# A change to a kernel

A Trainium2 kernel in raw Bass. Each change is traced through the code before it is run; then its result is given, and at the end why.

## The inputs

From the reference program:

~~~python
kernel_name = 'mk_lm_tower_d2_tok_ids512_r4_41dcf4'
~~~

The reference program's inputs, by name, type and shape:

~~~text
x: int32 [8, 512]
L0_tok_w: float32 [50257, 128]
L0_attn_in_proj_w: float32 [512, 128]
L0_attn_conv_fwd_w: float32 [256, 1, 7]
L0_attn_conv_fwd_b: float32 [256]
L0_attn_proj_fwd_w: float32 [256, 256]
L0_attn_proj_fwd_b: float32 [256]
L0_attn_conv_bwd_w: float32 [256, 1, 7]
L0_attn_conv_bwd_b: float32 [256]
L0_attn_proj_bwd_w: float32 [256, 256]
L0_attn_proj_bwd_b: float32 [256]
L0_attn_diag_weight: float32 [256]
L0_attn_gate_scale: float32 [1]
L0_attn_out_proj_w: float32 [128, 256]
L0_attn_ln_g: float32 [128]
L0_attn_ln_b: float32 [128]
L0_ffn_Ws: float32 [128, 8]
L0_ffn_bs: float32 [8]
L0_ffn_W1: float32 [8, 128, 512]
L0_ffn_b1: float32 [8, 512]
L0_ffn_W2: float32 [8, 512, 128]
L0_ffn_b2: float32 [8, 128]
L1_attn_in_proj_w: float32 [772, 128]
L1_attn_conv_w: float32 [512, 1, 4]
L1_attn_conv_b: float32 [512]
L1_attn_dt_bias: float32 [4]
L1_attn_A_log: float32 [4]
L1_attn_D_skip: float32 [4]
L1_attn_norm_w: float32 [256]
L1_attn_ssm_out_w: float32 [128, 256]
L1_attn_fuse_w: float32 [128, 256]
L1_attn_fuse_b: float32 [128]
L1_ffn_gate_w: float32 [128, 8]
L1_ffn_gate_b: float32 [8]
L1_ffn_w1: float32 [8, 128, 256]
L1_ffn_b1: float32 [8, 256]
L1_ffn_w2: float32 [8, 256, 128]
L1_ffn_b2: float32 [8, 128]
~~~

## The kernel

This version passes the check below. Parts that the changes do not touch are left out, as marked.

~~~python
from contextlib import ExitStack
import numpy as np
import concourse.bass as bass
from concourse import mybir
F32 = mybir.dt.float32
I32 = mybir.dt.int32
ALU = mybir.AluOpType
ACT = mybir.ActivationFunctionType
AX = mybir.AxisListType.X
P = 128
D = 128
NSEQ = 8
T = 512
NT = T // P
VOCAB = 50257
EPS = 1e-5
DI = 256
HB = DI // P
TAPS = 7
PAD = TAPS
XW = PAD + T + PAD
E = 8
F0 = 512
F1 = 256
CH = 512
CB = CH // P
MT = 4
NH = 4
# ... lines 29 to 35 stand in the diff
        return ctx.enter_context(nc.sbuf_tensor(stage + name, shape, dt))
    def pb(name):
        return ctx.enter_context(nc.psum_tensor(stage + name, [P, 512], F32))
    def sem(name):
        return ctx.enter_context(nc.semaphore(stage + name))
    return sb, pb, sem
def slabs(eng, step):
    with eng.Fori(0, PAIRS - 1) as i:
        step(2 * i, 0, False)
        step(2 * i + 1, 1, False)
    step(NSEQ - 2, 0, False)
    step(NSEQ - 1, 1, True)
class Steps:
    def __init__(self, eng, sem, per, ahead=0):
        self.eng, self.sem, self.per, self.ahead = eng, sem, per, ahead
        self.n = 0
        self.base = 0
    def slab(self, s):
        self.n, self.base = 0, self.per * s + self.ahead
    def mark(self, ins):
        ins.then_inc(self.sem, 1)
# ... lines 57 to 69 left out
def expert_loads(w, k, n):
# ... lines 71 to 77 left out
    for g in range(f // P):
        loads.append((all_w2[:, :, D * g:D * (g + 1)], w2[:, P * g:P * (g + 1), :].rearrange("e p d -> p e d")))
        loads.append((all_b1[:, :, g], b1.rearrange("e (g p) -> p g e", p=P)[:, g]))
    for j in range(NT):
        loads.append((all_b2[P // NT * j:P // NT * (j + 1)], b2.partition_broadcast(P // NT)))
    assert len(loads) == EXPERT_LOADS[n]
    return loads
def sorted_tiles(picks):
    return GROUPS * (picks * NSEQ * NT // GROUPS + E - 1)
def build(nc, w, out):
    rows_in = nc.dram_tensor("rows_in", (sorted_tiles(2) * P, D), F32, kind="Internal").ap()
    rows_out = nc.dram_tensor("rows_out", (sorted_tiles(2) * P, D), F32, kind="Internal").ap()
    with ExitStack() as ctx:
        sb, pb, sem = parts(nc, ctx)
        k = {}
        k["h"] = sb("h", [P, NSEQ * NT, D])
# ... lines 94 to 96 left out
            k[name] = sb("mask_" + name, [P, P])
        k["mhalf"] = sb("minus_half", [P, 2 * NT])
        k["eps"] = sb("eps", [P, 2 * NT])
        k["held"] = sem("held")
        k["inv_di"] = sb("inv_di", [P, 2 * NT])
        k["rank"] = sb("rank", [P, E])
        k["z_w"] = sb("z_w", [P, DI])
        k["dt_w"] = sb("dt_w", [P, NH])
        k["xbc_w"] = sb("xbc_w", [P, CH])
        k["mtap"] = sb("mtap", [P, CB, MT])
        k["conv_b"] = sb("conv_b", [P, CB])
        k["dt_b"] = sb("dt_b", [P, NH])
        k["a_neg"] = sb("a_neg", [P, NH])
        k["skip"] = sb("skip", [P, HB, P])
        k["fuse_w"] = sb("fuse_w", [P, HB, 2, D])
        k["fuse_b"] = sb("fuse_b", [P, D])
        k["moe0_in"] = sem("moe0_in")
# ... lines 114 to 120 stand in the diff
            k["zeros"] = sb0("zeros", [P, D])
            k["xz_w"] = sb0("xz_w", [P, 2 * DI])
            k["tap"] = sb0("tap", [P, 2, HB, TAPS])
            k["proj_w"] = sb0("proj_w", [P, 2, HB, DI])
            k["tap_b"] = sb0("tap_b", [P, 2 * HB])
            k["diag"] = sb0("diag", [P, HB])
            k["out_w"] = sb0("out_w", [P, HB, D])
            k["ln_g"] = sb0("ln_g", [P, D])
            k["ln_b"] = sb0("ln_b", [P, D])
            expert_tensors(k, sb0, 0, F0)
            setup(nc, w, k)
            attention0(nc, w, k, expert_loads(w, k, 0), rows_in)
            sorted_mixture(nc, k, 0, F0, 1, rows_in, rows_out)
        with ExitStack() as half:
            sb1, _, _ = parts(nc, half)
# ... lines 136 to 146 stand in the diff
        xz_nat = sb("xz_nat", [P, 4, D])
        proj_nat = sb("proj_nat", [P, 2, HB, DI])
        conv_bias = sb("conv_bias", [P, 2, HB])
        proj_bias = sb("proj_bias", [P, 2 * HB])
        gate_scale = sb("gate_scale", [P, 1])
        out_nat = sb("out_nat", [P, DI])
        in_nat = sb("in_nat", [P, 6, D])
        dt_nat = sb("dt_nat", [NH, D])
        a_log = sb("a_log", [P, NH])
        a_exp = sb("a_exp", [P, NH])
        skip_col = sb("skip_col", [P, HB])
        norm_col = sb("norm_col", [P, HB])
        ssm_nat = sb("ssm_nat", [P, DI])
# ... lines 160 to 172 stand in the diff
            (proj_nat[:, 0], w["L0_attn_proj_fwd_w"].rearrange("(g p) c -> p g c", p=P)),
            (proj_nat[:, 1], w["L0_attn_proj_bwd_w"].rearrange("(g p) c -> p g c", p=P)),
            (k["tap"][:, 0], w["L0_attn_conv_fwd_w"].rearrange("(g p) o k -> p g (o k)", p=P)),
            (k["tap"][:, 1], w["L0_attn_conv_bwd_w"].rearrange("(g p) o k -> p g (o k)", p=P)),
            (out_nat[:], w["L0_attn_out_proj_w"]),
            (in_nat[:], w["L1_attn_in_proj_w"][0:6 * P].rearrange("(g p) d -> p g d", p=P)),
            (dt_nat[:], w["L1_attn_in_proj_w"][6 * P:6 * P + NH]),
            (k["mtap"][:], w["L1_attn_conv_w"].rearrange("(g p) o k -> p g (o k)", p=P)),
            (ssm_nat[:], w["L1_attn_ssm_out_w"]),
            (fuse_nat[:], w["L1_attn_fuse_w"].rearrange("o (g m) -> o g m", g=2)),
        ]
        small = [
            (gate_scale[:], row(w["L0_attn_gate_scale"])),
            (k["ln_g"][:], row(w["L0_attn_ln_g"])), (k["ln_b"][:], row(w["L0_attn_ln_b"])),
            (k["dt_b"][:], row(w["L1_attn_dt_bias"])), (a_log[:], row(w["L1_attn_A_log"])),
# ... lines 188 to 205 stand in the diff
        def _(sp):
            with nc.allow_non_contiguous_dma("bias columns"):
                sp.dma_start(k["ids"][:], w["x"].rearrange("s (j p) -> p (s j)", p=P)).then_inc(ids_in, 16)
                for dst, src in early + small:
                    sp.dma_start(dst, src).then_inc(weights_in, 16)
        @block.gpsimd
        def _(pool):
            for name in ("zeros", "ident", "ones", "le", "lt", "ge", "gt"):
                nc.gpsimd.memset(k[name][:], 0.0 if name in ("zeros", "ident") else 1.0).then_inc(consts, 1)
            nc.gpsimd.memset(k["mhalf"][:], -0.5).then_inc(consts, 1)
            nc.gpsimd.memset(k["eps"][:], EPS).then_inc(consts, 1)
            nc.gpsimd.memset(k["inv_di"][:], 1.0 / DI).then_inc(consts, 1)
            for e in range(E):
                nc.gpsimd.memset(k["rank"][:, e:e + 1], float(E - e)).then_inc(consts, 1)
            pool.wait_ge(consts, 10 + E)
            for name, cmp, cm, step, fill in (("ident", ALU.not_equal, 1, -1, 1.0), ("le", ALU.is_ge, -1, 1, 0.0),
                                              ("lt", ALU.is_gt, -1, 1, 0.0), ("ge", ALU.is_ge, 1, -1, 0.0),
                                              ("gt", ALU.is_gt, 1, -1, 0.0)):
# ... lines 224 to 231 stand in the diff
            pe.wait_ge(consts, n_consts)
            pe.wait_ge(weights_in, 16 * n_weights)
            g = [0]
            def group(work):
                if g[0] >= 8:
                    pe.wait_ge(group_used, g[0] - 7)
                last = work(bank[g[0] % 8])
                last.then_inc(group_ready, 1)
                g[0] += 1
            def transposes(sources):
                def work(b):
                    for n, src in enumerate(sources):
                        rows = src.shape[0]
                        last = nc.tensor.transpose(b[:, P * n:P * n + rows], src, k["ident"][0:rows, 0:rows])
                    return last
                return work
            group(transposes([xz_nat[:, n, :] for n in range(4)]))
# ... lines 249 to 252 left out
            group(transposes([in_nat[:, 2 + b, :] for b in range(CB)]))
            pe.wait_ge(group_used, 3)
            def bias_products(b):
                for d in range(2):
                    for o in range(HB):
                        for c in range(HB):
                            last = nc.tensor.matmul(b[:, HB * d + o:HB * d + o + 1],
                                                    k["proj_w"][:, d, c, P * o:P * (o + 1)], conv_bias[:, d, c:c + 1],
# ... lines 261 to 271 left out
        def _(act):
            act.wait_ge(weights_in, 16 * n_weights)
# ... lines 274 to 290 left out
            for n in range(2 * HB):
                last = nc.scalar.activation(k["tap_b"][:, n:n + 1], bank[g[0] % 8][:, n:n + 1], ACT.Identity,
                                            bias=proj_bias[:, n:n + 1])
# ... lines 294 to 296 left out
            for c in range(HB):
                last = nc.scalar.activation(k["fuse_w"][:, c].rearrange("p g d -> p (g d)"),
                                            bank[g[0] % 8][:, 2 * D * c:2 * D * (c + 1)], ACT.Copy,
                                            scale=norm_col[:, c:c + 1])
            last.then_inc(group_used, 1)
        @block.vector
        def _(dve):
            dve.wait_ge(weights_in, 16 * n_weights)
            dve.wait_ge(consts, n_consts)
            for c in range(HB):
                nc.vector.tensor_scalar(k["skip"][:, c, :], k["ident"][:], skip_col[:, c:c + 1], None, ALU.mult)
            dve.wait_ge(exp_ready, 1)
            nc.vector.tensor_scalar(k["a_neg"][:], a_exp[:], -1.0, None, ALU.mult)
# ... lines 310 to 318 left out
def stat_steps(nc, k, st, f, src, var_ready):
# ... lines 320 to 322 left out
    nc.vector.sem_inc(k["held"], 1)
# ... lines 324 to 327 left out
def normalise(nc, k, st, f, s, u, var_ready, rstd_ready, xn_ready):
    stat_steps(nc, k, st, f, k["h"][:, bass.ds(NT * s, NT), :], var_ready)
    nc.vector.wait_ge(rstd_ready, s + 1)
    for j in range(NT):
        tile = k["h"][:, bass.ds(NT * s + j, 1), :].rearrange("p a d -> p (a d)")
        last = nc.vector.tensor_scalar(f["xn"][u][:, j, :], tile, f["mv"][:, j, 0:1], f["rstd"][:, j:j + 1],
                                       ALU.subtract, ALU.mult)
    last.then_inc(xn_ready, 1)
def rstd_steps(nc, pool, f, k, var_ready, var_eps, rstd_ready, n):
    pool.wait_ge(var_ready, n)
    nc.gpsimd.tensor_tensor(f["var"][:], f["var"][:], k["eps"][:, 0:NT], ALU.add).then_inc(var_eps, 1)
    pool.wait_ge(var_eps, n)
    nc.gpsimd.tensor_tensor(f["rstd"][:], f["var"][:], k["mhalf"][:, 0:NT], ALU.pow).then_inc(rstd_ready, 1)
def attention0(nc, w, k, loads, rows_in):
    with ExitStack() as ctx:
        sb, pb, sem = parts(nc, ctx, "a_")
# ... lines 344 to 346 left out
        xp = [sb(f"xp{u}", [P, HB, XW]) for u in range(2)]
        conved = [sb(f"conved{u}", [P, 2, HB, T]) for u in range(2)]
        RING = 8
# ... lines 350 to 363 left out
        prod_ready, sum_ready, fwd_ready = sem("prod"), sem("sum"), sem("fwd")
# ... lines 365 to 371 left out
        UNIT = 1 + TAPS - 2
        SUMS = TAPS - 1
        def steps(eng, step):
# ... lines 375 to 377 left out
            step(NSEQ - 2, 0, 1)
            step(NSEQ - 1, 1, 0)
        def span(d, t):
            at = t if d == 0 else 2 * PAD - t
            return slice(at, at + T)
        @block.sync
        def _(sp):
            n_rows = sorted_tiles(2)
            sp.dma_start(rows_in.rearrange("(p n) d -> p n d", n=n_rows),
                         k["zeros"][:].unsqueeze(1).broadcast_to([P, n_rows, D])).then_inc(k["blank"], 16)
            with nc.allow_non_contiguous_dma("bias columns"):
                for dst, src in loads:
                    sp.dma_start(dst, src).then_inc(k["moe0_in"], 16)
        @block.vector
        def _(dve):
            dve.sem_inc(y_ready, 1)
            dve.sem_inc(out_used, 1)
            for u in range(2):
                nc.vector.memset(xp[u][:, :, 0:PAD], 0.0).then_inc(edges, 1)
                nc.vector.memset(xp[u][:, :, PAD + T:XW], 0.0).then_inc(edges, 1)
# ... lines 398 to 404 stand in the diff
            def scale(s, u):
                dve.wait_ge(rstd_ready, s + 1)
                for j in range(NT):
                    tile = h[:, bass.ds(NT * s + j, 1), :].rearrange("p a d -> p (a d)")
# ... lines 409 to 437 stand in the diff
                if left == 2:
                    stats(s + 2)
                if left:
                    conv(s + 1, 1 - u, 0, range(TAPS))
                if left == 2:
                    scale(s + 2, u)
                for g in range(HB):
                    dve.wait_ge(silu_ready, 4 * s + 4 + g)
                    a = st.mark(nc.vector.tensor_tensor(both[:, g, :], mix[:, g, :], mix[:, 2 + g, :], ALU.add))
                    st.need(a)
                    b = st.mark(nc.vector.scalar_tensor_tensor(both_d[:, g, :], xp[u][:, g, PAD:PAD + T],
                                                               k["diag"][:, g:g + 1], both[:, g, :],
                                                               ALU.mult, ALU.add))
                    dve.wait_ge(front_used, FRONT * s + 4 + g)
                    st.need(b)
                    nc.vector.tensor_tensor(y[:, g, :], both_d[:, g, :], gate[u][:, g, :], ALU.mult).then_inc(y_ready, 1)
                if left:
                    conv(s + 1, 1 - u, 1, range(TAPS))
                dve.wait_ge(out_ready, s + 1)
                res = bank[7][:].rearrange("p (j d) -> p j d", d=D)
                stat_steps(nc, k, st, f2, res, var2_ready)
                dve.wait_ge(rstd2_ready, s + 1)
                for j in range(NT):
                    n = st.mark(nc.vector.tensor_scalar(nrm[:, j, :], res[:, j, :], f2["mv"][:, j, 0:1],
                                                        f2["rstd"][:, j:j + 1], ALU.subtract, ALU.mult))
                st.need(n)
                n = st.mark(nc.vector.tensor_tensor(nrm_g[:], nrm[:],
                                                    k["ln_g"][:].unsqueeze(1).broadcast_to([P, NT, D]), ALU.mult))
                st.need(n)
                n = st.mark(nc.vector.tensor_tensor(nrm_b[:], nrm_g[:],
                                                    k["ln_b"][:].unsqueeze(1).broadcast_to([P, NT, D]), ALU.add))
                st.need(n)
                hs = h[:, bass.ds(NT * s, NT), :]
                nc.vector.tensor_tensor(hs, hs, nrm_b[:], ALU.add).then_inc(out_used, 1)
                if left == 2:
                    st.end()
            steps(dve, step)
        @block.gpsimd
        def _(pool):
            def sums(s, u, g):
                out = conved[u][:, 1, g, :]
                for t in range(1, TAPS):
                    n = TAPS * g + t
                    pool.wait_ge(prod_ready, HB * TAPS * s + n + 1)
                    if t == 1:
                        first = prod[(n - 1) % RING][:]
                    else:
                        first = out
                        pool.wait_ge(sum_ready, HB * SUMS * s + SUMS * g + t - 1)
# ... lines 487 to 495 stand in the diff
                if left:
                    for g in range(HB):
                        sums(s + 1, 1 - u, g)
                rstd_steps(nc, pool, f2, k, var2_ready, var2_eps, rstd2_ready, s + 1)
            steps(pool, step)
        @block.tensor
        def _(pe):
            pe.wait_ge(edges, 6)
            def front(s, u):
                x = f["xf"][u][:, PAD:PAD + T]
                pe.wait_ge(xn_ready, s + 1)
                for j in range(NT):
                    last = nc.tensor.transpose(bank[6][:, P * j:P * (j + 1)], f["xn"][u][:, j, :], k["ident"][:])
                last.then_inc(front_ready, 1)
                pe.wait_ge(front_used, FRONT * s + 1)
                for g in range(HB):
                    nc.tensor.matmul(FRONT_BANK[1 + g][:], k["xz_w"][:, P * g:P * (g + 1)], x,
# ... lines 513 to 520 left out
            def step(s, u, left):
                pe.wait_ge(silu_ready, 4 * s + 1)
                for d in range(2):
                    if d == 0:
                        pe.wait_ge(fwd_ready, HB * (s + 1))
                    else:
                        pe.wait_ge(sum_ready, HB * SUMS * (s + 1))
                    for g in range(HB):
                        for c in range(HB):
                            last = nc.tensor.matmul(bank[2 * d + g][:], k["proj_w"][:, d, c, P * g:P * (g + 1)],
                                                    conved[u][:, d, c, :], start=(c == 0), stop=(c == HB - 1))
# ... lines 532 to 546 left out
        def _(act):
            act.wait_ge(edges, 6)
            act.sem_inc(silu_ready, 1)
            def take(s, n):
                act.wait_ge(front_ready, FRONT * s + n + 1)
                return FRONT_BANK[n][:]
            def front_x(s, u):
                nc.scalar.activation(f["xf"][u][:, PAD:PAD + T], take(s, 0), ACT.Copy).then_inc(front_used, 1)
                for g in range(HB):
                    nc.scalar.activation(xp[u][:, g, PAD:PAD + T], take(s, 1 + g), ACT.Copy).then_inc(front_used, 1)
            def front_z(s, u):
                for g in range(HB):
                    nc.scalar.activation(gate[u][:, g, :], take(s, 3 + g), ACT.Silu).then_inc(front_used, 1)
            def products(s, u, numbers, first=False):
                for n in numbers:
                    g, t = n // TAPS, n % TAPS
                    if n >= RING or not first:
                        before = n - RING
                        sums = SUMS * (before // TAPS) + max(before % TAPS, 1)
                        act.wait_ge(sum_ready, HB * SUMS * s + sums)
                    nc.scalar.activation(prod[n % RING][:], xp[u][:, g, span(1, t)], ACT.Copy,
                                         scale=k["tap"][:, 1, g, t:t + 1]).then_inc(prod_ready, 1)
            ALL = HB * TAPS
# ... lines 570 to 576 stand in the diff
                if left:
                    act.wait_ge(sum_ready, HB * SUMS * (s + 1))
                    act.wait_ge(front_used, FRONT * (s + 2))
                act.wait_ge(y_ready, 2 * s + 1)
                turn = 0
                for d in range(2):
                    for g in range(HB):
                        if left:
                            products(s + 1, 1 - u, range(turn, turn + 2), first=True)
                            turn += 2
                        lo, hi = (1, T) if d == 0 else (0, T - 1)
                        act.wait_ge(proj_ready, 4 * s + 2 * d + g + 1)
                        nc.scalar.activation(mix[:, 2 * d + g, lo:hi], bank[2 * d + g][:, lo:hi], ACT.Silu,
                                             bias=k["tap_b"][:, 2 * d + g:2 * d + g + 1]).then_inc(silu_ready, 1)
                if left:
                    products(s + 1, 1 - u, range(turn, ALL), first=True)
                if left == 2:
# ... lines 594 to 598 left out
def attention1(nc, k, loads):
    with ExitStack() as ctx:
        sb, pb, sem = parts(nc, ctx, "c_")
# ... lines 602 to 606 left out
        xbc = sb("xbc", [P, CB, REACH + T + REACH])
        centre = [sb(f"centre{i}", [P, T]) for i in range(2)]
        prod = [sb(f"prod{b}", [P, 1 + (2 - b) * REACH, T]) for b in range(HB)]
        act_x = [sb(f"act_x{u}", [P, 2, CB, T]) for u in range(2)]
# ... lines 611 to 645 left out
        prod_ready, conv_sum = [sem(f"prod_ready{b}") for b in range(HB)], sem("conv_sum")
        sums_ready, dec_ready, conv_ready, silu_ready = sem("sums"), sem("dec"), sem("conv"), sem("silu")
# ... lines 648 to 660 left out
        CONVED = 1 + 2 * (CB - HB)
        def block_step(blk):
            return 1 if blk == 0 else 2 + blk
        def span(t, d):
            at = t if d == 0 else 2 * REACH - t
            return slice(at, at + T)
        def chunk(c):
            return c % 2, c // 2 if c % 2 == 0 else NT - 1 - c // 2
        SUMS = (("gt", "le"), ("lt", "ge"))
# ... lines 670 to 673 left out
        def per_head(t):
            return t.unsqueeze(2).broadcast_to([P, NH, HD])
        def steps(eng, step):
# ... lines 677 to 679 left out
            step(NSEQ - 2, 0, 1)
            step(NSEQ - 1, 1, 0)
# ... lines 682 to 687 left out
        def _(dve):
            dve.sem_inc(out_used, 1)
# ... lines 690 to 695 left out
            CONV = (CB - HB) * (1 + 2 * (MT - 2)) + MT - 2
            AHEAD = 2 * (2 * NT + 2 + CONV)
            st = Steps(dve, dve_step, AHEAD // 2 + C + 1, ahead=AHEAD)
# ... lines 699 to 702 left out
            def scale(s, u):
                dve.wait_ge(rstd_ready, s + 1)
                for j in range(NT):
                    tile = h[:, bass.ds(NT * s + j, 1), :].rearrange("p a d -> p (a d)")
                    last = nc.vector.tensor_scalar(f["xn"][u][:, j, :], tile, f["mv"][:, j, 0:1],
                                                   f["rstd"][:, j:j + 1], ALU.subtract, ALU.mult)
                last.then_inc(xn_ready, 1)
            def dt_in(s):
                dve.wait_ge(front_used, FRONT * s + 3)
                n = st.mark(nc.vector.tensor_tensor(dt_x[:], dt_raw[:],
                                                    k["dt_b"][:].unsqueeze(1).broadcast_to([P, NT, NH]), ALU.add))
                st.need(n)
                nc.vector.scalar_tensor_tensor(dt_n[:], dt_x[:], -1.0, dt_x[:], ALU.mult, ALU.min).then_inc(dtx_ready, 1)
            def dt_out(s, u):
                dve.wait_ge(sp_ready, s + 1)
                n = st.mark(nc.vector.scalar_tensor_tensor(dt[u][:], dt_x[:], 0.0, dt_l[:], ALU.max, ALU.add))
                st.need(n)
                nc.vector.tensor_tensor(da[u][:], dt[u][:], k["a_neg"][:].unsqueeze(1).broadcast_to([P, NT, NH]),
                                        ALU.mult).then_inc(da_ready, 1)
            def block1(s, u, first=False):
                if not first:
                    dve.wait_ge(conv_sum, ADDS * s)
                dve.wait_ge(front_used, FRONT * s + block_step(1) + 1)
                for n, (t, d) in enumerate([(REACH, 0)] + SUMMED[1]):
                    nc.vector.tensor_scalar(prod[1][:, n, :], xbc[:, 1, span(t, d)], tap_of(1, t), None,
                                            ALU.mult).then_inc(prod_ready[1], 1)
                to, acc = act_x[u][:, 1, 1, :], prod[1][:, 0, :]
                dve.wait_ge(prod_ready[1], MT * s + 1)
                for t in range(REACH - 1, -1, -1):
                    if t < REACH - 1:
                        st.need(st.n)
                    ins = nc.vector.scalar_tensor_tensor(to, xbc[:, 1, span(t, 1)], tap_of(1, t), acc,
                                                         ALU.mult, ALU.add)
                    acc = to
                    if t > 0:
                        st.mark(ins)
                    else:
                        ins.then_inc(conv_ready, 1)
            def conv(s, u, blk):
                dve.wait_ge(front_used, FRONT * s + block_step(blk) + 1)
                mid = centre[blk % 2]
                n = st.mark(nc.vector.tensor_scalar(mid[:], xbc[:, blk, REACH:REACH + T], tap_of(blk, REACH), None,
                                                    ALU.mult))
                acc, done = [mid[:], mid[:]], [n, n]
                for t, d in TERMS:
                    st.need(done[d])
                    ins = nc.vector.scalar_tensor_tensor(act_x[u][:, d, blk, :], xbc[:, blk, span(t, d)],
                                                         tap_of(blk, t), acc[d], ALU.mult, ALU.add)
                    if t > 0:
                        done[d] = st.mark(ins)
                    else:
                        ins.then_inc(conv_ready, 1)
                    acc[d] = act_x[u][:, d, blk, :]
            def own_dve(s, u, c):
                d, j = chunk(c)
                dve.wait_ge(own_ready, C * s + c + 1)
                nc.vector.tensor_tensor(heads(xdt[:, c, :]), heads(OWN[c % 2][:, 0:DI]),
                                        per_head(dt[u][:, j, :]), ALU.mult).then_inc(xdt_ready, 1)
                nc.vector.tensor_tensor(cb[c % 2][:], OWN[c % 2][:, DI + P:DI + 2 * P],
                                        k[SUMS[d][1]][:], ALU.mult).then_inc(cb_ready, 1)
            def mix(s, c):
                dve.wait_ge(decay_ready, C * s + c + 1)
                dve.wait_ge(cb_ready, C * s + c + 1)
                nc.vector.tensor_tensor(mixer[:, c], decay[c % 2][:],
                                        cb[c % 2][:].unsqueeze(1).broadcast_to([P, NH, P]),
                                        ALU.mult).then_inc(mixer_ready, 1)
            def own(s, u, c, first=False):
                if c >= 2 or not first:
# ... lines 771 to 774 left out
            def recur(s, u, c):
                d, j = chunk(c)
                dve.wait_ge(y_ready, C * s + c + 1)
                if c >= 2:
                    n = st.mark(nc.vector.tensor_tensor(heads(y_off[d][:]), heads(Y[d][:, DI:2 * DI]),
                                                        per_head(dec[u][:, OUT[d], j, :]), ALU.mult))
                    st.need(n)
                    nc.vector.tensor_tensor(y_sum[d][:], Y[d][:, 0:DI], y_off[d][:], ALU.add).then_inc(y_used, 1)
                    dve.wait_ge(y_used, C * s + c + 1)
                    nc.vector.tensor_tensor(y[:, c, :], y_sum[d][:], zs[u][:, j, :], ALU.mult).then_inc(y2_ready, 1)
                else:
                    n = st.mark(nc.vector.tensor_copy(y_sum[d][:], Y[d][:, 0:DI]))
                    st.need(n)
                    dve.sem_inc(y_used, 1)
                    nc.vector.tensor_tensor(y[:, c, :], y_sum[d][:], zs[u][:, j, :], ALU.mult).then_inc(y2_ready, 1)
# ... lines 790 to 792 left out
                elif c < CS:
                    dve.wait_ge(st_ready, CS * s + c + 1)
                    dve.wait_ge(sd_ready, (CS - 2) * s + c - 1)
                    nc.vector.tensor_tensor(state[d][:], state_d[d][:], ST[d][:, 0:DI], ALU.add).then_inc(st_used, 1)
            st.n, st.base = 0, 0
            for s in range(2):
                stats(s)
                scale(s, s)
                block1(s, s, first=s == 0)
                dt_in(s)
                conv(s, s, 2)
                dt_out(s, s)
                conv(s, s, 3)
                if s == 0:
                    for c in range(C):
                        own(0, 0, c, first=True)
                    mix(0, C - 1)
            assert st.n == AHEAD, (st.n, AHEAD)
            def norm(s, half):
                dve.wait_ge(rr_ready, 2 * s + half + 1)
                for c in range(NT * half, NT * (half + 1)):
                    nc.vector.tensor_scalar(yn[:, c, :], y[:, c, :], rr[:, c:c + 1], None, ALU.mult).then_inc(yn_ready, 1)
            def step(s, u, left):
# ... lines 816 to 833 left out
                if left == 2:
                    block1(s + 2, u)
                    dt_in(s + 2)
                    conv(s + 2, u, 2)
                    dt_out(s + 2, u)
                dve.wait_ge(out_ready, NT * s + NT + 2)
                n = st.mark(nc.vector.tensor_tensor(o[:], OUT_BANK[:].rearrange("p (j d) -> p j d", d=D),
                                                    k["fuse_b"][:].unsqueeze(1).broadcast_to([P, NT, D]), ALU.add))
                st.need(n)
                hs = h[:, bass.ds(NT * s, NT), :]
                nc.vector.tensor_tensor(hs, hs, o[:], ALU.add).then_inc(out_used, 1)
                if left == 2:
                    conv(s + 2, u, 3)
# ... lines 847 to 850 left out
        def _(pool):
            def seg(s, u, c, first=False):
                d, j = chunk(c)
                if c >= 2 or not first:
                    pool.wait_ge(seg_ready, C * s + c - 1)
                nc.gpsimd.tensor_tensor(seg_in[c % 2][:], k[SUMS[d][1]][:].unsqueeze(1).broadcast_to([P, NH, P]),
                                        da[u][:, j, :].unsqueeze(2).broadcast_to([P, NH, P]),
                                        ALU.mult).then_inc(seg_in_ready, 1)
            def into_state(s, u, c):
                d, j = chunk(c)
                pool.wait_ge(xdt_ready, C * s + c + 1)
                nc.gpsimd.tensor_tensor(heads(xdd[:, c, :]), heads(xdt[:, c, :]), per_head(dec[u][:, INTO[d], j, :]),
                                        ALU.mult).then_inc(xdd_ready, 1)
            def conv_sums(s, u, blk):
                terms = SUMMED[blk]
                for i, (t, d) in enumerate(terms):
                    pool.wait_ge(prod_ready[blk], (1 + len(terms)) * s + i + 2)
# ... lines 868 to 871 left out
                    nc.gpsimd.tensor_tensor(to, prod[blk][:, 0, :] if i < chain else to, prod[blk][:, 1 + i, :],
                                            ALU.add).then_inc(conv_sum, 1)
            def rms(s, half):
                cols = slice(NT * half, NT * (half + 1))
                pool.wait_ge(ss_ready, C * s + NT * (half + 1))
                nc.gpsimd.tensor_tensor(ms[:, cols], ss[:, cols], k["inv_di"][:, cols], ALU.mult).then_inc(ms_step, 1)
                pool.wait_ge(ms_step, 4 * s + 2 * half + 1)
                nc.gpsimd.tensor_tensor(mse[:, cols], ms[:, cols], k["eps"][:, cols], ALU.add).then_inc(ms_step, 1)
                pool.wait_ge(ms_step, 4 * s + 2 * half + 2)
                nc.gpsimd.tensor_tensor(rr[:, cols], mse[:, cols], k["mhalf"][:, cols], ALU.pow).then_inc(rr_ready, 1)
            for s in range(2):
# ... lines 883 to 885 left out
                if s == 0:
                    pool.wait_ge(da_ready, 1)
                    pool.wait_ge(dec_ready, 1)
                    for c in range(C):
                        seg(0, 0, c, first=True)
                        if 1 <= c <= CS:
                            into_state(0, 0, c - 1)
            def step(s, u, left):
                if left:
                    pool.wait_ge(da_ready, s + 2)
                for c in range(C):
# ... lines 897 to 899 left out
                    if 2 <= r < CS:
                        d, j = chunk(r)
                        pool.wait_ge(st_used, CS * s + r - 1)
                        nc.gpsimd.tensor_tensor(heads(state_d[d][:]), heads(state[d][:]),
                                                per_head(dec[u][:, TOTAL, j, :]), ALU.mult).then_inc(sd_ready, 1)
# ... lines 905 to 918 left out
        def _(pe):
            pe.wait_ge(edges, 6)
            pe.sem_inc(out_ready, 2)
# ... lines 922 to 925 left out
            def front_tokens(s, u, first=False):
                if not first:
# ... lines 928 to 933 left out
            def front_products(s, u, first=False):
                x = f["xf"][u]
                pe.wait_ge(front_used, FRONT * s + 1)
                for n in range(1, 2 + CB):
                    if not first and n <= 3:
# ... lines 939 to 956 left out
            def front(s, u, first=False):
                front_tokens(s, u, first)
                front_products(s, u, first)
# ... lines 960 to 968 left out
            def own(s, u, c):
# ... lines 970 to 981 left out
                elif c == 0:
                    pe.wait_ge(dec_ready, s + 1)
                pe.wait_ge(seg_in_ready, C * s + c + 1)
                nc.tensor.matmul(SEG[c % 2][:], k[SUMS[d][0]][:], seg_in[c % 2][:].rearrange("p h l -> p (h l)"),
# ... lines 986 to 1011 left out
            front(0, 0, first=True)
            dt_sums(0, 0)
            pe.wait_ge(silu_ready, 2 * CB)
# ... lines 1015 to 1018 left out
            def step(s, u, left):
# ... lines 1020 to 1023 left out
                for c in range(C):
                    if c + LEAD < C:
                        recur(s, u, c + LEAD)
                    if left:
                        if c == 0:
                            pe.wait_ge(silu_ready, 2 * CB * (s + 2))
# ... lines 1030 to 1060 left out
        def _(act):
            act.wait_ge(edges, 6)
            act.sem_inc(yt_used, 1)
            def own(s, c, first=False):
# ... lines 1065 to 1067 left out
                if c >= 2 or not first:
# ... lines 1069 to 1078 left out
            def products(s, numbers):
                act.wait_ge(front_used, FRONT * s + 2)
                for n in numbers:
                    t, d = (REACH, 0) if n == 0 else TERMS[n - 1]
                    nc.scalar.activation(prod[0][:, n, :], xbc[:, 0, span(t, d)], ACT.Copy,
                                         scale=k["mtap"][:, 0, t:t + 1]).then_inc(prod_ready[0], 1)
            def front_tokens(s, u):
                nc.scalar.activation(f["xf"][u][:, PAD:PAD + T], take(s, 0)[:], ACT.Copy).then_inc(front_used, 1)
            def front(s, u, between=lambda j: None):
# ... lines 1088 to 1091 left out
                products(s, range(3))
                into_sbuf(s, 2)
                between(0)
                products(s, range(3, 5))
                into_sbuf(s, 3)
                between(1)
                products(s, range(5, 7))
# ... lines 1099 to 1109 left out
            def silu(s, u, blk):
                for d in range(2):
                    if blk == 0:
                        act.wait_ge(conv_sum, ADDS * s + len(TERMS) - 1 + d)
                    elif (blk, d) == (1, 0):
# ... lines 1115 to 1117 left out
                    nc.scalar.activation(act_x[u][:, d, blk, :], act_x[u][:, d, blk, :], ACT.Silu,
                                         bias=k["conv_b"][:, blk:blk + 1]).then_inc(silu_ready, 1)
# ... lines 1120 to 1124 left out
            for s in range(2):
# ... lines 1126 to 1131 left out
                if s == 0:
                    for c in range(C):
                        own(0, c, first=True)
# ... lines 1135 to 1162 left out
def sorted_mixture(nc, k, n, width, picks, rows_in, rows_out, out=None):
    with ExitStack() as ctx:
        sb, pb, sem = parts(nc, ctx, f"s{n}_")
        G = width // P
        NTT = NSEQ * NT
        NA = picks * NTT
        GT = NTT // GROUPS
        GA = picks * GT
        TILES = sorted_tiles(picks)
        GTILES = TILES // GROUPS
        RING = 4
        LAG = 3
        rows_in, rows_out = rows_in[0:P * TILES, :], rows_out[0:P * TILES, :]
        GS = NSEQ // GROUPS
# ... lines 1177 to 1196 left out
        first = sb("first", [P, TILES])
# ... lines 1198 to 1212 left out
        cnt_ready, sums_ready, pos_ready = sem("cnt_ready"), sem("sums"), sem("pos_ready")
        scattered = [sem(f"scattered{g}") for g in range(GROUPS)]
        gathered = [sem(f"gathered{i}") for i in range(PAIRS)]
# ... lines 1216 to 1240 left out
        def _(dve):
            for g in range(GROUPS):
# ... lines 1243 to 1249 left out
                tiles = slice(GT * g, GT * (g + 1))
                dve.wait_ge(stat_step, 2 * g + 2)
                nc.vector.tensor_copy(var[:, tiles], mv[:, tiles, 1]).then_inc(var_ready, 1)
            for t in range(NTT):
                if t % GT == 0:
                    dve.wait_ge(rstd_ready, t // GT + 1)
                nc.vector.tensor_scalar(xn_all[:, t, :], h[:, t, :], mv[:, t, 0:1], rstd[:, t:t + 1],
                                        ALU.subtract, ALU.mult).then_inc(xn_ready, 1)
            seq = [0]
            def do(ins):
                ins.then_inc(seq_step, 1)
                seq[0] += 1
                dve.wait_ge(seq_step, seq[0])
            def over_e(t, m=GT):
                return t.unsqueeze(2).broadcast_to([P, m, E])
            def route(g):
                tiles = slice(GT * g, GT * (g + 1))
                mine = slice(GA * g, GA * (g + 1))
                b = {name: big[name][:, tiles, :] for name in big}
                c = {name: col[name][:, tiles] for name in col}
                lg = logit[:, tiles, :]
# ... lines 1271 to 1274 left out
                def top(pick, logits, mx):
                    do(nc.vector.tensor_tensor(b["eq"], logits, over_e(mx), ALU.is_equal))
                    do(nc.vector.tensor_tensor(b["rk"], b["eq"], k["rank"][:].unsqueeze(1).broadcast_to([P, GT, E]),
                                               ALU.mult))
# ... lines 1279 to 1284 left out
                if picks == 2:
                    do(nc.vector.scalar_tensor_tensor(b["rest"], pick_of(0), -3.0e38, lg, ALU.mult, ALU.add))
# ... lines 1287 to 1289 left out
                nc.vector.tensor_reduce(cnt[:, g, :], picked[:, mine, :].rearrange("p n e -> p e n"), AX,
                                        ALU.add).then_inc(cnt_ready, 1)
                dve.wait_ge(sums_ready, g + 1)
                before, total = (bank[4 + g][:, E * m:E * (m + 1)] for m in range(2))
                do(nc.vector.tensor_scalar(tot_i[:, g], total, float(P - 1), None, ALU.add))
# ... lines 1295 to 1297 left out
                do(nc.vector.tensor_tensor_scan(end[:, g, :], k["ones"][:, 0:E], pad_f[:, g, :],
                                                float(P * GTILES * g), ALU.mult, ALU.add))
                do(nc.vector.tensor_tensor(start[:, g], end[:, g], pad_f[:, g], ALU.subtract))
                do(nc.vector.scalar_tensor_tensor(init[:, g], start[:, g], -1.0, before, ALU.add, ALU.add))
                for e in range(E):
                    nc.vector.tensor_tensor_scan(run[:, g, e, :], k["ones"][:, 0:GA], picked[:, mine, e],
                                                 init[:, g, e:e + 1], ALU.mult, ALU.add).then_inc(seq_step, 1)
                seq[0] += E
                dve.wait_ge(seq_step, seq[0])
                do(nc.vector.tensor_tensor(sel[:, mine, :], run[:, g].rearrange("p e n -> p n e"), picked[:, mine, :],
                                           ALU.mult))
                do(nc.vector.tensor_reduce(pos_f[:, mine], sel[:, mine, :], AX, ALU.add))
                nc.vector.tensor_copy(pos[:, mine], pos_f[:, mine]).then_inc(pos_ready, 1)
                ts = slice(GTILES * g, GTILES * (g + 1))
                do(nc.vector.tensor_tensor(past[:, ts], over_e(first[:, ts], GTILES),
                                           end[:, g].unsqueeze(1).broadcast_to([P, GTILES, E]), ALU.is_ge))
                do(nc.vector.tensor_reduce(tile_e[:, ts], past[:, ts], AX, ALU.add))
# ... lines 1315 to 1317 left out
                if picks == 1:
                    do(nc.vector.tensor_reduce(c["sum"], b["ex"], AX, ALU.add))
                    do(nc.vector.reciprocal(weight_of(0), c["sum"]))
                else:
                    do(nc.vector.tensor_scalar(c["den"], c["ed"], 1.0, None, ALU.add))
                    do(nc.vector.reciprocal(weight_of(0), c["den"]))
                    do(nc.vector.tensor_tensor(weight_of(1), c["ed"], weight_of(0), ALU.mult))
            dve.wait_ge(pool_const, 1)
            do(nc.vector.tensor_copy(first[:], first_i[:]))
            for g in range(GROUPS):
                dve.wait_ge(logit_ready, GS * (g + 1))
                do(nc.vector.tensor_tensor(logit[:, GT * g:GT * (g + 1), :],
                                           bank[1 + 2 * g][:, 0:GT * E].rearrange("p (t e) -> p t e", e=E),
                                           k[f"r_b{n}"][:].unsqueeze(1).broadcast_to([P, GT, E]), ALU.add))
                route(g)
            dve.wait_ge(k[f"moe{n}_in"], 16 * EXPERT_LOADS[n])
            def tile_round(i, u):
# ... lines 1335 to 1340 left out
                if is_tile(i, LAG):
# ... lines 1342 to 1346 left out
                    nc.vector.tensor_tensor(ys[v][:], bank[4 + v % 2][:, 0:D], we[v][:, B2], ALU.add).then_inc(ys_ready, 1)
            lagged(dve, tile_round)
            adds = 0
            for s in range(NSEQ):
                if s % 2 == 0:
                    dve.wait_ge(gathered[s // 2], 16 * picks * 2 * NT)
                for pick in range(picks):
                    if pick:
                        dve.wait_ge(add_step, adds)
                    for t in range(NT * s, NT * (s + 1)):
                        at = column(t, pick)
                        nc.vector.scalar_tensor_tensor(h[:, t, :], back[:, at, :], weight[:, at:at + 1], h[:, t, :],
                                                       ALU.mult, ALU.add).then_inc(add_step, 1)
                        adds += 1
        @block.gpsimd
        def _(pool):
            nc.gpsimd.iota(first_i[:], pattern=[[P, TILES]], base=0, channel_multiplier=0).then_inc(pool_const, 1)
            for g in range(GROUPS):
                tiles = slice(GT * g, GT * (g + 1))
                pool.wait_ge(var_ready, g + 1)
                nc.gpsimd.tensor_tensor(var[:, tiles], var[:, tiles], eps, ALU.add).then_inc(var_eps, 1)
                pool.wait_ge(var_eps, g + 1)
                nc.gpsimd.tensor_tensor(rstd[:, tiles], var[:, tiles], mhalf, ALU.pow).then_inc(rstd_ready, 1)
# ... lines 1370 to 1377 left out
            for g in range(GROUPS):
                for u in range(RING):
                    pool.wait_ge(ys_out[u], 16 * len(range(u, GTILES * (g + 1), RING)))
                for t in range(GT * g, GT * (g + 1)):
                    for pick in range(picks):
                        at = column(t, pick)
                        pool.indirect_dma_start(out=back[:, at, :], out_offset=None,
                                                in_=rows_out[0:P * GTILES * (g + 1), :],
                                                in_offset=bass.IndirectOffsetOnAxis(ap=pos[:, at:at + 1], axis=0)
                                                ).then_inc(gathered[t // (2 * NT)], 16)
        @block.sync
        def _(sp):
# ... lines 1390 to 1409 left out
            if out is not None:
                for s in range(NSEQ):
# ... lines 1412 to 1414 left out
                sp.wait_ge(k["stored"], 16 * NSEQ)
# ... lines 1416 to 1472 left out
        def _(act):
            for g in range(GROUPS):
# ... lines 1475 to 1479 left out
                tiles = slice(GT * g, GT * (g + 1))
                act.wait_ge(shift_ready, g + 1)
                nc.scalar.activation(*((big["ex"][:, tiles], big["shift"][:, tiles]) if picks == 1 else
                                       (col["ed"][:, tiles], col["d"][:, tiles])), ACT.Exp).then_inc(ex_ready, 1)
# ... lines 1484 to 1498 left out
_INS = ['x', 'L0_tok_w', 'L0_attn_in_proj_w', 'L0_attn_conv_fwd_w', 'L0_attn_conv_fwd_b', 'L0_attn_proj_fwd_w',
        'L0_attn_proj_fwd_b', 'L0_attn_conv_bwd_w', 'L0_attn_conv_bwd_b', 'L0_attn_proj_bwd_w', 'L0_attn_proj_bwd_b',
        'L0_attn_diag_weight', 'L0_attn_gate_scale', 'L0_attn_out_proj_w', 'L0_attn_ln_g', 'L0_attn_ln_b',
        'L0_ffn_Ws', 'L0_ffn_bs', 'L0_ffn_W1', 'L0_ffn_b1', 'L0_ffn_W2', 'L0_ffn_b2', 'L1_attn_in_proj_w',
        'L1_attn_conv_w', 'L1_attn_conv_b', 'L1_attn_dt_bias', 'L1_attn_A_log', 'L1_attn_D_skip', 'L1_attn_norm_w',
        'L1_attn_ssm_out_w', 'L1_attn_fuse_w', 'L1_attn_fuse_b', 'L1_ffn_gate_w', 'L1_ffn_gate_b', 'L1_ffn_w1',
        'L1_ffn_b1', 'L1_ffn_w2', 'L1_ffn_b2']
def kernel(**inputs):
# ... lines 1507 to 1516 left out
    out = nc.dram_tensor("out", (NSEQ, T, D), _mybir.dt.float32, kind="ExternalOutput").ap()
# ... lines 1518 to 1520 left out
~~~

## The check

Each version is built for the chip and then run in the instruction-level simulator with its race detector on. The run must end, and the outputs must be finite and agree with the reference within bounds. A version can fail by a data race, a semaphore race, a deadlock, NaN or inf, wrong values, a read of memory that it has not written, or a refusal by the build. The simulator fills memory that was never written with NaN and refuses most reads of bytes that still belong to an earlier tile. The race detector takes semaphore waits and drains, with what follows from them, as order. Queue order serves between TensorE's matmuls and transposes, except in the row-tile case below; on another engine it does not order a compute instruction's write after an earlier compute instruction's read, whatever the distance. It also counts as data races, when nothing orders them, two engines on one PSUM bank and 32-partition quadrant, reads included; two matmuls from different row tiles of one tiling mode into one bank and quadrant; and two Pool instructions in which different Q7 cores both read or both write the same 16 partitions, the cores being counted from each operand's start partition. A wait on an engine's compute instruction covers its earlier compute instructions. Most reads of SBUF or PSUM bytes last written under another tensor's name are refused, padding included.

## Change 1, to the kernel above

~~~diff
--- before.py
+++ after.py
@@ -29,7 +29,7 @@
 HD = 64
 PAIRS = NSEQ // 2
 EXPERT_LOADS = [3 + 2 * f // P + NT for f in (F0, F1)]
-EARLY = 6
+EARLY = 4
 GROUPS = 2
 def parts(nc, ctx, stage=""):
     def sb(name, shape, dt=F32):
@@ -114,7 +114,7 @@
         k["moe1_in"] = sem("moe1_in")
         k["stored"] = sem("stored")
         k["blank"] = sem("blank")
-        k["gathered"] = sem("late_gathered")
+        k["gathered"] = sem("rows_gathered")
         with ExitStack() as half:
             sb0, _, _ = parts(nc, half)
             k["ids"] = sb0("ids", [P, NSEQ * NT], I32)
@@ -136,11 +136,11 @@
             expert_tensors(k, sb1, 1, F1)
             attention1(nc, k, expert_loads(w, k, 1))
             sorted_mixture(nc, k, 1, F1, 2, rows_in, rows_out, out)
-def gather(pool, w, k, tiles, gathered):
+def gather(pool, w, k, tiles):
     for n in tiles:
         pool.indirect_dma_start(out=k["h"][:, n, :], out_offset=None, in_=w["L0_tok_w"],
                                 in_offset=bass.IndirectOffsetOnAxis(ap=k["ids"][:, n:n + 1], axis=0),
-                                ).then_inc(gathered, 16)
+                                ).then_inc(k["gathered"], 16)
 def setup(nc, w, k):
     with ExitStack() as ctx:
         sb, pb, sem = parts(nc, ctx)
@@ -160,13 +160,13 @@
         fuse_nat = sb("fuse_nat", [P, 2, D])
         fuse_t = sb("fuse_t", [P, 2, D])
         bank = [pb(f"setup_bank{i}") for i in range(8)]
-        ids_in, weights_in, gathered = sem("ids_in"), sem("weights_in"), sem("gathered")
+        ids_in, weights_in = sem("ids_in"), sem("weights_in")
         consts = sem("consts")
         group_ready, group_used = sem("group_ready"), sem("group_used")
         exp_ready = sem("exp_ready")
         def row(a):
             return a.partition_broadcast(P)
-        def cols(a, n):
+        def cols(a):
             return a.rearrange("(b p) -> p b", p=P)
         early = [
             (xz_nat[:], w["L0_attn_in_proj_w"].rearrange("(g p) d -> p g d", p=P)),
@@ -188,18 +188,14 @@
             (k["fuse_b"][:], row(w["L1_attn_fuse_b"])),
         ]
         for d, n in enumerate(("fwd", "bwd")):
-            for g in range(HB):
-                small.append((conv_bias[:, d, g:g + 1], w[f"L0_attn_conv_{n}_b"][g * P:(g + 1) * P].unsqueeze(1)))
-                small.append((proj_bias[:, HB * d + g:HB * d + g + 1],
-                              w[f"L0_attn_proj_{n}_b"][g * P:(g + 1) * P].unsqueeze(1)))
+            small.append((conv_bias[:, d], cols(w[f"L0_attn_conv_{n}_b"])))
+            small.append((proj_bias[:, HB * d:HB * (d + 1)], cols(w[f"L0_attn_proj_{n}_b"])))
+        small += [(k["diag"][:], cols(w["L0_attn_diag_weight"])), (norm_col[:], cols(w["L1_attn_norm_w"])),
+                  (k["conv_b"][:], cols(w["L1_attn_conv_b"]))]
         for g in range(HB):
-            small.append((k["diag"][:, g:g + 1], w["L0_attn_diag_weight"][g * P:(g + 1) * P].unsqueeze(1)))
-            small.append((norm_col[:, g:g + 1], w["L1_attn_norm_w"][g * P:(g + 1) * P].unsqueeze(1)))
             for j in range(2):
                 small.append((skip_col[HD * j:HD * (j + 1), g:g + 1],
                               w["L1_attn_D_skip"][2 * g + j:2 * g + j + 1].partition_broadcast(HD)))
-        for g in range(CB):
-            small.append((k["conv_b"][:, g:g + 1], w["L1_attn_conv_b"][g * P:(g + 1) * P].unsqueeze(1)))
         n_weights = len(early) + len(small)
         block = ctx.enter_context(nc.Block())
         @block.sync
@@ -224,8 +220,8 @@
                 nc.gpsimd.affine_select(out=k[name][:], in_=k[name][:], compare_op=cmp, fill=fill, base=0,
                                         pattern=[[step, P]], channel_multiplier=cm).then_inc(consts, 1)
             pool.wait_ge(ids_in, 16)
-            gather(pool, w, k, range(EARLY * NT), gathered)
-            pool.wait_ge(gathered, 16 * EARLY * NT)
+            gather(pool, w, k, range(EARLY * NT))
+            pool.wait_ge(k["gathered"], 16 * EARLY * NT)
         n_consts = 10 + E + 5
         @block.tensor
         def _(pe):
@@ -398,7 +394,7 @@
             nc.vector.memset(mix[:, 0:2, 0:1], 0.0).then_inc(edges, 1)
             nc.vector.memset(mix[:, 2:4, T - 1:T], 0.0).then_inc(edges, 1)
             dve.wait_ge(edges, 6)
-            AHEAD = 2 * 2 * NT + HB * UNIT
+            AHEAD = 2 * 2 * NT + 2 * HB * UNIT
             st = Steps(dve, dve_step, 2 * NT + HB * UNIT + 2 * HB + 2 * NT + NT + 2, ahead=AHEAD)
             def stats(s):
                 stat_steps(nc, k, st, f, h[:, bass.ds(NT * s, NT), :], var_ready)
@@ -409,29 +405,32 @@
                     last = nc.vector.tensor_scalar(f["xn"][u][:, j, :], tile, f["mv"][:, j, 0:1],
                                                    f["rstd"][:, j:j + 1], ALU.subtract, ALU.mult)
                 last.then_inc(xn_ready, 1)
-            def conv(s, u, g, taps):
+            def conv(s, u, g, taps, d=0):
                 dve.wait_ge(front_used, FRONT * s + 2 + g)
-                out = conved[u][:, 0, g, :]
+                out = conved[u][:, d, g, :]
                 for t in taps:
-                    w = k["tap"][:, 0, g, t:t + 1]
+                    w = k["tap"][:, d, g, t:t + 1]
                     if t == 0:
-                        ins = nc.vector.tensor_scalar(out, xp[u][:, g, span(0, t)], w, None, ALU.mult)
+                        ins = nc.vector.tensor_scalar(out, xp[u][:, g, span(d, t)], w, None, ALU.mult)
                     else:
                         st.need(st.n)
-                        ins = nc.vector.scalar_tensor_tensor(out, xp[u][:, g, span(0, t)], w, out, ALU.mult, ALU.add)
+                        ins = nc.vector.scalar_tensor_tensor(out, xp[u][:, g, span(d, t)], w, out, ALU.mult, ALU.add)
                     if t < TAPS - 1:
                         st.mark(ins)
+                    elif d == 0:
+                        ins.then_inc(fwd_ready, 1)
                     else:
-                        ins.then_inc(fwd_ready, 1)
+                        ins.then_inc(sum_ready, SUMS)
             st.n, st.base = 0, 0
             stats(0)
             scale(0, 0)
             stats(1)
             scale(1, 1)
             for g in range(HB):
-                conv(0, 0, g, range(TAPS))
+                for d in range(2):
+                    conv(0, 0, g, range(TAPS), d)
             assert st.n == AHEAD
-            dve.wait_ge(k["gathered"], 16 * (NSEQ - EARLY) * NT)
+            dve.wait_ge(k["gathered"], 16 * NSEQ * NT)
             def step(s, u, left):
                 if left:
                     st.slab(s)
@@ -487,9 +486,7 @@
                     nc.gpsimd.tensor_tensor(out, first, prod[n % RING][:], ALU.add).then_inc(sum_ready, 1)
             rstd_steps(nc, pool, f, k, var_ready, var_eps, rstd_ready, 1)
             rstd_steps(nc, pool, f, k, var_ready, var_eps, rstd_ready, 2)
-            gather(pool, w, k, range(EARLY * NT, NSEQ * NT), k["gathered"])
-            for g in range(HB):
-                sums(0, 0, g)
+            gather(pool, w, k, range(EARLY * NT, NSEQ * NT))
             def step(s, u, left):
                 if left == 2:
                     rstd_steps(nc, pool, f, k, var_ready, var_eps, rstd_ready, s + 3)
@@ -570,7 +567,7 @@
             front_x(0, 0)
             front_z(0, 0)
             act.wait_ge(front_used, FRONT)
-            products(0, 0, range(ALL), first=True)
+            act.sem_inc(prod_ready, ALL)
             front_x(1, 1)
             front_z(1, 1)
             def step(s, u, left):
~~~

### Trace

1. The hunks in order.
 - EARLY goes from 6 to 4.
 - `k["gathered"]` gets a new name string. `gather` loses its semaphore parameter and always increments `k["gathered"]`; setup's own `gathered` is gone.
 - `cols` loses a parameter.
 - The bias loads become column-block DMAs into conv_bias, proj_bias, diag, norm_col and conv_b.
 - Setup's Pool waits on `k["gathered"]`.
 - DVE AHEAD grows by HB*UNIT.
 - `conv` gains `d`; for d = 1 it increments sum_ready by SUMS. The prologue runs both directions for slab 0, and the DVE gather wait becomes 16*NSEQ*NT.
 - Pool loses `sums(0, 0, g)`.
 - Act replaces `products(0, ...)` by `act.sem_inc(prod_ready, ALL)`.

2. Gather counts. Setup issues range(16) tiles, each +16, so 256, and Pool waits for 16*4*4 = 256. At that moment nothing else has been issued on this semaphore, so only the full 256 meets it. Attention0 issues range(16, 32), another 256, and DVE waits for 16*8*4 = 512, the exact total. The danger of two DMA batches on one semaphore is that the later batch fills an earlier count. Here the later batch is issued by Pool after its own wait for 256, so that cannot happen.

3. Are rows of h read before they arrive? Before the 512 wait, DVE runs stats and scale for slabs 0 and 1, which are tiles 0 to 7. The setup batch holds tiles 0 to 15 and Pool waited for it inside the setup block. Slab 2 is first touched by `stats(s + 2)` in step 0, after the 512 wait. Gathers 16 to 31 write tiles of slabs 4 to 7, disjoint from those read in the prologue. The ids tensor lives in sb0, which encloses attention0.

4. Bias loads. `conv_bias[:, d]` is [128, 2], and `cols` turns a 256-vector into [p, b] with element b*128 + p, the same value that the old slice g*P + p put in column g. proj_bias columns 2d to 2d+1 match HB*d+g. conv_b is [128, 4] from 512 values. The partition is dim 0 on the SBUF side. The last DRAM dim is strided, inside `allow_non_contiguous_dma`; it gives a few hundred descriptors, far below the 65,535 limit. The count `n_weights` is computed from the lists after the edit. The skip_col halves are kept. All printed calls of `cols` pass one argument.

5. Step counts on DVE. With TAPS = 7, UNIT = 6: t = 0 to 5 are marked and t = 6 is not, for either d. The old total was 16 + 12, so stats and scale account for 16. The new prologue has four convs, 24 marks, total 40; AHEAD = 16 + 2*2*6 = 40. The assert holds, and `slab(s)` uses base per*s + 40. In-loop convs for d = 0 still give six marks, so `per` is right.

6. The conv calls in the loop are `conv(s + 1, 1 - u, 0, range(TAPS))` and `conv(s + 1, 1 - u, 1, range(TAPS))`: d defaults to 0, so writes and fwd_ready are as before. In the prologue fwd_ready gets one per g, two in all, and PE waits for HB*(0+1) = 2.

7. Does conv for d = 1 read data that is ready? It reads `xp[0][:, g, span(1, t)]`: t = 0 gives 14 to 526, t = 6 gives 8 to 520, within XW = 526. The centre comes from Act's front_x, whose increments are 1 for xf and 2, 3 for g = 0, 1; the wait is `2 + g`. The edges are covered by `dve.wait_ge(edges, 6)`. Tap plane 1 is loaded by `k["tap"][:, 1]`, and DVE waited for weights_in in setup. The accumulations read and write `out`; `st.need(st.n)` before each t > 0 waits on the previous mark, so the same-engine read-after-write is held by a semaphore. The operands are plain fp32 SBUF and a [P,1] scalar.

8. Values: products with taps t = 0 to 6 of direction 1 summed in order is what Act and Pool computed, up to rounding. Slab 0 alone is affected.

9. sum_ready. DVE adds 6 for g = 0 and 6 for g = 1, 12 in all. PE in step 0 waits for 12, and so does Act (`HB * SUMS * (s + 1)`). Can Pool's increments mix in and let PE pass early? Pool's slab-1 sums first wait prod_ready >= 14 + 0 + 1 + 1 = 16. Act issues slab-1 products only after its own wait for sum_ready 12. So Pool's first increment follows both DVE ones, and 12 can only be met by DVE. Pool's next wait, t = 2 at g = 0, is 12 + 1 = 13: DVE's 12 plus its own first. A middle trip, s = 3, has slab 4 base 48, equal to 12 + 3*12. The last, slab 7, ends at 96, matching PE's 12*8.

10. prod_ready. Act adds 14 by sem_inc, after `act.wait_ge(front_used, FRONT)`. The sequencer increment may fire early, but no waiter exists below 16: the only printed waiter is Pool, whose first target is now 16. It therefore needs 14 plus two real products. Slab 2 starts from 28, as before.

11. The prod ring. Slab 1 with first=True writes slots 0 to 7 unwaited; nothing used them earlier now. For n = 8, before = 0, sums = 1, and the wait is 12 + 1 = 13, Pool's first add of slab 1, which reads slots 0 and 1. n = 9 is the same, and n = 13 waits for 12 + 5. These hold.

12. Write hazards on conved[0] plane 1. The next writer is Pool's sums(2) in step 1, behind Act's slab-2 products. Act reaches those after step 0's proj_ready waits, whose matmuls read conved[0], and after sum_ready of DVE. Both the earlier write and the reads are ordered. For xp[0], Act's rewrite for slab 2 sits in lines left out. DVE reads xp[0] again in step 0 for the diag term, later than the new conv reads, so whatever covers that later read covers these.

13. Removed waits and deadlock. Pool no longer waits for slab 0 products and goes straight to step 0, where rstd waits var_ready 3 from DVE's step 0. DVE's prologue needs rstd 1 and 2, front_used and the gathers, none of which needs Pool past its gather. Act needs DVE's 12 and front_used, with PE's front independent of sums. No cycle appears.

14. Is an increment of 6 on a DVE instruction legal? The Trainium skill's overview says compute semaphores step by 1, which may be a convention. The passing code steps by 2 only through `pe.sem_inc(out_ready, 2)`, a sequencer form, so it does not settle this. A build refusal is the remaining doubt, and it stays open.

15. Weighing: no certain fault. The riskiest new access is DVE's write of conved[0][:, 1] read by PE, closed by `pe.wait_ge(sum_ready, HB * SUMS * (s + 1))` with Pool held behind Act's wait for 12. The forecast is a pass, with a small chance of refusal over the increment of 6.

Verdict before the run: it passes the check (chance of passing: 87 in 100).

### Result

The version passed the check.

## Why change 1 passed

A near version failed with a semaphore race:

~~~text
SemaphoreRace: DVE (I-8273) waits for semaphore $105 rows_gathered >= 320, which can be met by Pool (I-915) (incremented it to 272), Pool (I-918) (incremented it to 288), Pool (I-921) (incremented it to 304), Pool (I-924) (incremented it to 320) and also by Pool (I-951) (incremented it to 464), Pool (I-954) (incremented it to 480), Pool (I-957) (incremented it to 496), Pool (I-960) (incremented it to 512): on hardware the wait may pass after either.
~~~

From that version to this one:

~~~diff
--- before.py
+++ after.py
@@ -431,9 +431,9 @@
                     conv(0, 0, g, range(TAPS), d)
             assert st.n == AHEAD
+            dve.wait_ge(k["gathered"], 16 * NSEQ * NT)
             def step(s, u, left):
                 if left:
                     st.slab(s)
                 if left == 2:
-                    dve.wait_ge(k["gathered"], 16 * NT * (s + 3))
                     stats(s + 2)
                 if left:
~~~

The change puts both halves of the token gather on one semaphore, `k["gathered"]`, and the wait on it could most easily have broken. Setup issues 16 gathers (256), and `pool.wait_ge(k["gathered"], 16 * EARLY * NT)` holds Pool until all have landed. Attention0 then issues 16 more (256) without a wait between them. DVE waits once, before its first `step`, for `16 * NSEQ * NT` = 512. That is every increment there is, so no subset can satisfy it.

The near version instead waited for `16 * NT * (s + 3)` inside `step`. At s = 2 that is 320, meant to stand for tiles 16 to 19, which `stats(4)` reads. The message says the last 64 can come from I-915, I-918, I-921 and I-924, or equally from I-951, I-954, I-957 and I-960. The count therefore does not say which rows have arrived. The deciding rule is the message's: a wait must not be satisfiable by different increments. The Trainium skill's DMA page agrees: DMAs in flight that share a semaphore can fill each other's count, and only the full amount means that all have landed. Its targets 192 and 256, at s = 0 and 1, lie within the first batch, which Pool has already awaited.

The trace in hindsight. The forecast was right. Step 2 decided it: 256 from setup behind Pool's wait, 256 more, and a DVE wait at "the exact total" of 512. It also named the near version's danger, one batch filling another's count, but only between the two batches; the fault shown lies inside the second. Step 9 does the same work for sum_ready, where the targets 12 and 13 recount correctly.

Step 12 rested on left-out lines: the cover for Act's rewrite of xp[0] is taken as "whatever covers that later read". The result settles step 14's doubt for the build and the simulator: the increment of 6 was accepted. It settles nothing about that increment on the chip (not run).

To carry over. When several DMAs in flight increment one semaphore, check that each wait counts every increment except those ordered after the wait or after the increments that it counts. Short of that, a count does not say which transfers have landed.
